# A change to a kernel

A Trainium2 kernel in raw Bass. Each change is traced through the code before it is run; then its result is given, and at the end why.

## The inputs

The reference program's inputs, by name, type and shape:

~~~text
L0_attn_x: float32 [8, 1024, 256]
L0_attn_w_down_q: float32 [128, 256]
L0_attn_w_down_kv: float32 [128, 256]
L0_attn_w_up_q: float32 [1024, 128]
L0_attn_w_up_k: float32 [1024, 128]
L0_attn_w_up_v: float32 [1024, 128]
L0_attn_w_out: float32 [256, 1024]
L0_attn_ln_scale: float32 [256]
L0_attn_ln_bias: float32 [256]
L0_ffn_gate_W: float32 [256, 8]
L0_ffn_W1: float32 [8, 256, 128]
L0_ffn_b1: float32 [8, 128]
L0_ffn_W2: float32 [8, 128, 256]
L0_ffn_b2: float32 [8, 256]
L0_ffn_Ws1: float32 [256, 128]
L0_ffn_bs1: float32 [128]
L0_ffn_Ws2: float32 [128, 256]
L0_ffn_bs2: float32 [256]
L0_ffn_route_scale: float32 []
~~~

## The kernel

This version passes the check below. Parts that the changes do not touch are left out, as marked.

~~~python
import concourse.bass as bass
from concourse import mybir
from contextlib import ExitStack
class Once:
    def __init__(self, eng):
        self.eng, self.seen = eng, {}
    def wait_ge(self, sem, value):
        if self.seen.get(sem.name, 0) < value:
            self.eng.wait_ge(sem, value)
            self.seen[sem.name] = value
class Signal:
    def __init__(self, sem, by=1, begun=0):
        self.sem, self.by, self.at, self.n = sem, by, {}, begun
    def expect(self, keys):
        for key in keys:
            self.n += self.by
            self.at[key if isinstance(key, tuple) else (key,)] = self.n
        return self
    def __call__(self, *key):
        return self.sem, self.at[key]
    def past(self, *key):
        return self.sem, self.at.get(key, 0)
class Banks:
    def __init__(self, n, uses):
        self.of = {use: i % n for i, use in enumerate(uses)}
        self.before = {use: uses[i - n] if i >= n else None for i, use in enumerate(uses)}
def macaron_kernel(nc, a, out):
    fp32, fp32r, bf16 = mybir.dt.float32, mybir.dt.float32r, mybir.dt.bfloat16
    ALU, ACT, AX = mybir.AluOpType, mybir.ActivationFunctionType, mybir.AxisListType
    NB, S, D = 8, 1024, 256
    T = S // 128
    E, H = 8, 128
    NE = E + 1
    G = 2 * E + 1
    GK = 32 + G
    GF0 = 64
    NP = 8
    GP = 2
    NPT = 6
    NAT = 4
    NH = 4
    NX = 3
    EPS = 1e-5
    SCALE = 0.125
    BIG = 3.0e38
    LAG = 3
    AHEAD = 3
    def rows(x, b):
        return x[b * S:(b + 1) * S, :].rearrange("(i p) d -> p i d", p=128)
    x1 = nc.dram_tensor("x1", [NB * S, D], fp32, kind="Internal").ap()
    x2 = nc.dram_tensor("x2", [NB * S, D], fp32, kind="Internal").ap()
    ctx = ExitStack()
    X0 = ctx.enter_context(nc.sbuf_tensor("X0", [128, T, D], fp32))
    Y0 = ctx.enter_context(nc.sbuf_tensor("Y0", [128, T, D], fp32))
    XS = ctx.enter_context(nc.sbuf_tensor("XS", [128, T, D], fp32))
    ident = ctx.enter_context(nc.sbuf_tensor("ident", [128, 128], fp32))
    lns = ctx.enter_context(nc.sbuf_tensor("lns", [128, 4], fp32))
    WD = [ctx.enter_context(nc.sbuf_tensor(x, [128, 2 * 128], fp32)) for x in ("WDq", "WDkv")]
    WU = [ctx.enter_context(nc.sbuf_tensor(x, [128, S], fp32)) for x in ("WQ", "WK")]
    gWp = ctx.enter_context(nc.sbuf_tensor("gWp", [128, 2, 128], fp32r))
    b2s = ctx.enter_context(nc.sbuf_tensor("b2s", [GK, D], fp32r))
    sel, desc = (ctx.enter_context(nc.sbuf_tensor(x, [n, E], fp32)) for x, n in (("sel", 2 * E), ("desc", 128)))
    rsc, b1 = (ctx.enter_context(nc.sbuf_tensor(x, [128, n], fp32)) for x, n in (("rsc", 1), ("b1", NE)))
    ahead = Signal(ctx.enter_context(nc.semaphore("ahead")), 16).expect(range(5))
    def once():
        return [("stats", i) for i in range(4)] + [("spread", 0), None, None] + [("norm", i) for i in range(4)]
    counts = {}
    def ffn(tag, src, dst, second, held):
        with ExitStack() as local:
            def sb(name, shape, dt):
                return local.enter_context(nc.sbuf_tensor(tag + name, shape, dt))
            def sig(name, by=1):
                before = counts.get(name)
                counts[name] = now = Signal(before.sem if before else ctx.enter_context(nc.semaphore("f" + name)), by,
                                            before.n if before else 0)
                return now
            W2h, W2l = sb("W2h", [128, NE * D], fp32r), sb("W2l", [128, NE * D], fp32r)
            W1h, W1l = sb("W1h", [128, NE, 2, H], fp32r), sb("W1l", [128, NE, 2, H], fp32r)
            gWf = sb("gWf", [128, 2 * E], fp32)
            LT = sb("LT", [2 * E, S], fp32)
            GB = [sb(f"GB{i}", [128, E, 512], fp32) for i in range(2)]
            W1f, W2f = (g[:, :, :].rearrange("p e n -> p (e n)")[:, 0:NE * 2 * H] for g in GB)
            b2f = sb("b2f", [GK, D], fp32)
            XB = [X0, XS, sb("XB2", [128, T, D], fp32)]
            XH = [sb(f"XH{i}", [128, 2, S], fp32r) for i in range(2)]
            XL = [sb(f"XL{i}", [128, 2, S], fp32r) for i in range(2)]
            ST, MV, RS = sb("ST", [128, T, 6], fp32), sb("MV", [128, T, 2], fp32), sb("RS", [128, T], fp32)
            HALF = sb("HALF", [128, T], fp32)
            EG, SC = sb("EG", [128, T * E], fp32), sb("SC", [128, T, E], fp32)
# ... lines 90 to 92 left out
            DN, WA, WB = sb("DN", [128, T], fp32), sb("WA", [128, T], fp32), sb("WB", [128, T], fp32)
            GF = sb("GF", [128, T, E], fp32)
            G2 = sb("G2", [128, T, GF0 + E], fp32r)
            GT = [sb(f"GT{i}", [GK, S], fp32r) for i in range(2)]
            GR = [sb(f"GR{i}", [GF0 + E, S], fp32) for i in range(2)]
            GD = [nc.dram_tensor(f"{tag}GD{i}", [E, S], fp32, kind="Internal").ap() for i in range(2)]
            HB = [sb(f"HB{i}", [128, 512], fp32) for i in range(NH)]
            GF32 = [sb(f"GF32{i}", [128, 512], fp32) for i in range(NH)]
            GH = [sb(f"GH{i}", [128, 512], fp32r) for i in range(NH)]
            GL = [sb(f"GL{i}", [128, 512], fp32r) for i in range(NH)]
            PO = local.enter_context(nc.psum_tensor(tag + "PO", [128, 1024], fp32))
            PS = [local.enter_context(nc.psum_tensor(f"{tag}PS{i}", [128, 512], fp32)) for i in range(2)]
            PM = [local.enter_context(nc.psum_tensor(f"{tag}PM{i}", [128, 512], fp32)) for i in range(4)]
            units = [(b, t, e) for b in range(NB) for t in range(2) for e in range(NE)]
            N = len(units)
            last_unit = {b: 18 * b + 17 for b in range(NB)}
            def prepare(b):
                normed = [s and (s[0], b, 0, s[1]) for s in once()] if b or not second else []
                picks = [("pick", b, i) for i in range(8)]
                return (normed + [None] + [("turn", b, t, c) for t in range(2) for c in range(2)] + [None]
                        + [("logit", b, t) for t in range(2)] + [None, ("choose", b)] + picks
                        + [None] * 4 + [("gates", b)])
            def after():
                again = [s and (s[0], NB, r, s[1]) for r in range(2) for s in once()]
                return [None] * (2 * LAG + 2) + [("next", 0), None, None] + again if not second else []
            order, first = [], prepare(0)
# ... lines 119 to 121 left out
            for n in range(N + LAG):
                if n < N:
                    b, t, e = units[n]
                    if t == 0 and e == 0:
                        order += ready
                        ready = prepare(b + 1) if b + 1 < NB else after()
# ... lines 128 to 139 left out
            def named(*names):
                return [step for step in order if step[0] in names]
# ... lines 142 to 149 left out
            dve_w = sig("wd").expect(["w1"])
            stats = sig("stats").expect([s[1:3] for s in named("spread")])
            means = sig("means").expect([s[1:3] for s in named("spread")])
            scales = sig("scales", 2).expect([s[1:3] for s in named("spread")])
            normed = sig("normed").expect([s[1:3] for s in named("norm") if s[3] == 3])
            turned, high, low = (sig(x).expect([s[1:] for s in named("turn")]) for x in ("turned", "high", "low"))
            logits, logit_out = sig("logits").expect(halves), sig("logito").expect(halves)
            lined, sigm, picked = sig("lined").expect(batches), sig("sigm").expect(batches), sig("picked", 26).expect(batches)
            gate_t, gate_out = sig("gatet").expect(halves), sig("gateo", 2).expect(halves)
            landed = [sig(f"gd{t}", 16).expect(batches) for t in range(2)]
            spread = [[sig(f"gb{t}{e}", 16).expect(batches) for e in range(E)] for t in range(2)]
            upped, acted = sig("up").expect(range(N)), sig("acted").expect(range(N))
            gated = sig("gated").expect([n for n in range(N) if units[n][2] < E])
# ... lines 163 to 166 left out
            def gate_ready(n):
                return gated(n) if units[n][2] < E else acted(n)
# ... lines 169 to 172 left out
            def freed(use):
                if use[0] == "turn":
                    return low(*use[1:])
                if use[0] == "up":
                    return acted(use[1])
                if use[0] == "logit":
                    return logit_out(*use[1:])
                if use[0] == "choose":
                    return sigm(use[1])
                return gate_out(use[1], use[2])
            def tensor(pe):
                def take(ring, use):
                    if ring.before[use]:
                        pe.wait_ge(*freed(ring.before[use]))
                    return ring.of[use]
                for step in order:
# ... lines 189 to 239 left out
                    elif name == "down":
# ... lines 241 to 245 left out
                        for i in range(4):
                            o, tok = PO[:, i * D:(i + 1) * D], slice(i * 128, (i + 1) * 128)
                            if n and e == 0 and i % 2 == 0:
                                before = units[n - 1]
                                pe.wait_ge(*added(before[0], before[1], i // 2))
                            pe.eng.matmul(o, GH[n % NH][:, tok], W2h[:, cols], start=e == 0 and i % 2 == 0, stop=False,
                                          skip_group_check=True)
                            pe.eng.matmul(o, GH[n % NH][:, tok], W2l[:, cols], start=False, stop=False, skip_group_check=True)
# ... lines 254 to 319 left out
            def vector(dve):
                def then(ins):
                    ins.then_inc(picked.sem)
                    then.done += 1
                    dve.wait_ge(picked.sem, then.done)
                then.done = picked(0)[1] - 26
                def wide_of(x):
                    return x[:, :].unsqueeze(2).broadcast_to([128, T, E])
                descending = desc[:, :].unsqueeze(1).broadcast_to([128, T, E])
                for step in order:
# ... lines 330 to 335 left out
                    elif name in ("stats", "spread", "norm"):
                        _, b, r, i = step
                        X = Y0 if r else X0 if b == NB else XB[b % NX]
                        if name == "stats":
                            if b == NB:
                                dve.wait_ge(*(normed(NB, 0) if r else fetched(0)))
# ... lines 342 to 345 left out
                            if i == 3:
                                ins.then_inc(stats.sem)
                        elif name == "spread":
                            dve.wait_ge(*stats(b, r))
                            for k in range(T):
                                ins = dve.eng.bn_aggr(MV[:, k, :], ST[:, k, :])
# ... lines 352 to 414 left out
                    elif name == "gate":
                        n = step[1]
                        b, t, e = units[n]
                        if e < E:
                            dve.wait_ge(*acted(n))
                            dve.wait_ge(*spread[t][e](b))
                            dve.wait_ge(*low_h.past(n - NH))
                            dve.eng.tensor_tensor(GF32[n % NH][:, :], HB[n % NH][:, :], GB[t][:, e, :],
# ... lines 423 to 433 left out
            def gpsimd(pool):
# ... lines 435 to 447 left out
                for step in order:
                    name = step[0]
                    if name == "spread":
                        _, b, r, _ = step
                        pool.wait_ge(*means(b, r))
                        pool.eng.tensor_scalar(RS[:, :], MV[:, :, 1], EPS, None, ALU.add).then_inc(scales.sem)
                        pool.wait_ge(scales.sem, scales(b, r)[1] - 1)
                        pool.eng.tensor_tensor(RS[:, :], RS[:, :], HALF[:, :], ALU.pow).then_inc(scales.sem)
                    elif name == "w2":
                        pool.wait_ge(*act_w("w2"))
                        pool.wait_ge(*seconds("w2"))
                        if not second:
                            pool.eng.tensor_tensor(b2s[32:GK, :], b2f[32:GK, :], b2s[32:GK, :], ALU.subtract).then_inc(pool_w.sem)
                            pool.wait_ge(*pool_w("b2"))
                        pool.eng.tensor_tensor(W2l[:, :], W2f, W2h[:, :], ALU.subtract).then_inc(pool_w.sem)
                        pool.wait_ge(*pool_w("w2"))
                    elif name == "split":
                        n = step[1]
                        pool.wait_ge(*high_h(n))
                        pool.wait_ge(*downed.past(n - NH))
                        pool.eng.tensor_tensor(GL[n % NH][:, :], GF32[n % NH][:, :], GH[n % NH][:, :],
                                               ALU.subtract).then_inc(low_h.sem)
            def sync(sp):
                def load(b):
                    sp.wait_ge(*stored[b % NX].past(b - NX))
                    sp.eng.dma_start(XB[b % NX][:, :, :], rows(src, b)).then_inc(loaded[b % NX].sem, 16)
                if not second:
                    load(0)
                    for x, name in ((ident, "ident"), (gWf, "gate"), (sel, "sel"), (rsc, "rs"), (desc, "desc"), (b1, "b1")):
                        sp.eng.dma_start(x[:, :], a[name]).then_inc(small.sem, 16)
                sp.eng.dma_start(W1f, a["W1"]).then_inc(firsts.sem, 16)
                if not second:
                    sp.eng.dma_start(b2f[:, :], a["b2"]).then_inc(seconds.sem, 16)
                sp.eng.dma_start(W2f, a["W2"]).then_inc(seconds.sem, 16)
                for sem, count in held:
                    sp.wait_ge(sem, count)
                for b in range(1, NX):
                    load(b)
                for step in order:
                    name = step[0]
                    if name == "gates":
                        _, b = step
                        for t in range(2):
                            sl = slice(t * 512, (t + 1) * 512)
                            if b == 0:
                                sp.wait_ge(*(pool_w("w2") if t else dve_w("w1")))
                            sp.wait_ge(gate_out.sem, gate_out(b, t)[1] - 1)
                            for e in range(E):
                                sp.wait_ge(*spread[t][e].past(b - 2))
                            sp.eng.dma_start(GD[b % 2][:, sl], GR[b % 2][GF0:GF0 + E, sl]).then_inc(landed[t].sem, 16)
                        for t in range(2):
                            sl = slice(t * 512, (t + 1) * 512)
                            sp.wait_ge(*landed[t](b))
                            for e in range(E):
                                if b:
                                    sp.wait_ge(*gated(18 * (b - 1) + 9 * t + e))
                                line = GD[b % 2][e:e + 1, sl].broadcast_to([128, 512])
                                sp.eng.dma_start(GB[t][:, e, :], line).then_inc(spread[t][e].sem, 16)
                    elif name == "down":
                        b, t, e = units[step[1]]
                        if t == 1 and e == NE - 1:
                            sp.wait_ge(*added(b, 1, 1))
                            sp.eng.dma_start(rows(dst, b), XB[b % NX][:, :, :]).then_inc(stored[b % NX].sem, 16)
                            if b + NX < NB:
                                load(b + NX)
                    elif name == "next":
                        for x, source in ((lns, "ln"), (WD[0], "wdq"), (WD[1], "wdkv"), (WU[0], "wq"), (WU[1], "wk")):
                            sp.eng.dma_start(x[:, :], a[source]).then_inc(ahead.sem, 16)
                        sp.wait_ge(*stored[0](0))
                        sp.wait_ge(*stored[(NB - 2) % NX](NB - 2))
                        sp.eng.dma_start(X0[:, :, :], rows(dst, 0)).then_inc(fetched.sem, 16)
                for b in range(NB - NX, NB - 1 if not second else NB):
                    sp.wait_ge(*stored[b % NX](b))
            launch(tensor, scalar, vector, gpsimd, sync)
            return [stored[(NB - 1) % NX](NB - 1)]
    def launch(tensor, scalar, vector, gpsimd, sync):
        with nc.Block() as block:
            @block.tensor
            def _(eng):
                tensor(Once(eng))
            @block.scalar
            def _(eng):
                scalar(Once(eng))
            @block.vector
            def _(eng):
                vector(Once(eng))
            @block.gpsimd
            def _(eng):
                gpsimd(Once(eng))
            @block.sync
            def _(eng):
                sync(Once(eng))
    def attention(src, dst, held):
        with ExitStack() as local:
            def sb(name, shape, dt):
                return local.enter_context(nc.sbuf_tensor("at" + name, shape, dt))
            def sig(name, by=1):
                return Signal(ctx.enter_context(nc.semaphore("at" + name)), by)
            WV, WO = sb("WV", [128, S], fp32), sb("WO", [128, NP * D], fp32)
            COS, SIN = sb("COS", [128, S], fp32), sb("SIN", [128, S], fp32)
            ones = sb("ones", [128, 64], fp32)
            XB, Y = [X0, XS], Y0
            ST, MV, RS = sb("ST", [128, T, 6], fp32), sb("MV", [128, T, 2], fp32), sb("RS", [128, T], fp32)
            HALF, NG = sb("HALF", [128, T], fp32), sb("NG", [128, T], fp32)
            A, B = sb("A", [128, 2 * T], fp32), sb("B", [128, 2 * T], fp32)
            C = [[sb(f"CQ{i}", [128, S], fp32), sb(f"CKV{i}", [128, S], fp32)] for i in range(2)]
            HT = sb("HT", [128, 2, 512], fp32)
            U = sb("U", [128, 2, S], fp32)
            R = [sb(f"R{i}", [128, 512], fp32) for i in range(2)]
            VT = [sb(f"VT{i}", [128, 512], fp32) for i in range(2)]
            QH, QL, KH, KL = ([sb(f"{x}{i}", [128, S], fp32r) for i in range(2)] for x in ("QH", "QL", "KH", "KL"))
            SH = [sb(f"SH{t}", [128, 2, 512], fp32) for t in range(2)]
            V = [sb(f"V{i}", [128, T, 128], fp32) for i in range(2)]
            PT = [sb(f"PT{i}", [128, 2, 512], fp32) for i in range(NPT)]
            R, VT = R + [PT[1][:, h, :] for h in range(2)], VT + [PT[2][:, h, :] for h in range(2)]
            ACC = [sb(f"ACC{i}", [128, 2, 512], fp32) for i in range(3)]
            RSUM, RQ = [sb(f"RSUM{i}", [128, S], fp32) for i in range(2)], sb("RQ", [128, 2, 16], fp32)
            RI = sb("RI", [128, 16], fp32)
            RD = [nc.dram_tensor(f"atRD{i}", [2, S], fp32, kind="Internal").ap() for i in range(2)]
            AT = sb("AT", [128, NAT, S], fp32)
            NM = sb("NM", [128, 2, 2, 4, 2], fp32)
            MC, ML = sb("MC", [128, 2, 2, 4], fp32), [sb(f"ML{t}", [8, 128], fp32) for t in range(2)]
            MD = [nc.dram_tensor(f"atMD{i}", [2, 2 * 512], fp32, kind="Internal").ap() for i in range(2)]
            PO = local.enter_context(nc.psum_tensor("atPO", [128, 512], fp32))
            PS = [local.enter_context(nc.psum_tensor(f"atPS{i}", [128, 2, 512], fp32)) for i in range(3)]
            OT = local.enter_context(nc.psum_tensor("atOT", [128, 512], fp32))
            HI = [slice(0, 64), slice(64, 128)]
            NN = NB * NP
            PER = 8
            begin, early, late, end = ((0, 0), {}), ((0, 1), {}), ((1, 0), {}), ((1, 1), {})
            def at(table, m, period, *steps):
                (tick, _), steps_of = table
                steps_of.setdefault(2 * (PER * (m - 1) + period) + tick, []).extend(steps)
            TURNS = [(-21, late), (-20, late), (-17, early), (-17, late), (-9, early), (-9, late), (-8, early), (-8, late)]
            for m in range(NN):
                b, p = divmod(m, NP)
                if p == 0:
                    names = ("turn", "latent")
                    uses = [(name, b, t, i) for t in range(2) for name in names for i in range(2)]
                    if b == 0:
                        uses = [(name, b, t, i) for name in names for t in range(2) for i in range(2)]
                    for (period, table), use in zip(TURNS, uses):
                        at(table if b else early, m, period if b else -7, use)
                    if b:
                        for i in range(4):
                            at(end, m, -40 + i, ("stats", b, i))
                        for k in range(T):
                            at(end, m, -33 + k, ("norm", b, k))
                        at(end, m, -36, ("spread", b))
                for k, (i, t) in enumerate(((0, 0), (1, 0), (1, 1), (0, 1))):
                    at(early, m, k - 6, ("raise", m, i, t))
                    at(end, m, k - 5, ("rotate", m, i, t))
                at(end, m, -1, ("high", m, 1))
                at(early, m, 0, ("high", m, 0))
                at(end, m, 0, ("klow", m))
                at(early, m, 1, ("value", m, 0))
                at(end, m, 1, ("qlow", m))
                at(early, m, 6, ("value", m, 1))
                for t in range(2):
                    at(begin, m, 5 + 4 * t, ("minus", m, t))
                    at(late, m, 5 + 4 * t, ("row", m, t))
                    at(early, m, 6 + 4 * t, ("shift", m, t))
                    at(late, m, 14 + 4 * t, ("sum", m, t))
                if m < NN - 1:
                    at(end, m, 19, ("invert", m))
                    at(end, m, 20, ("inverse", m))
                    at(end, m, 21, ("broadcast", m))
                    at(begin, m, 23, ("divide", m, 0), ("divide", m, 1))
                if p % GP == GP - 1:
                    for u, (period, table) in enumerate([(24, early), (24, late), (27, late), (28, late)]):
                        at(table, m, period, ("outward", m, u))
                if p == NP - 1:
                    for u, period in enumerate((25, 26, 28, 30)):
                        at(end, m, period, ("store", b, u))
                        if b + 2 < NB:
                            at(end, m, period + 3 - u // 2, ("load", b + 2, u))
            at(end, NN - 4, 0, ("next", 0))
            for i in range(4):
                at(end, NN - 4, 3 + i, ("stats", NB, i))
            for k in range(T):
                at(end, NN - 4, 10 + k, ("norm", NB, k))
            at(end, NN - 4, 7, ("spread", NB))
            def tile(name, x):
                n, r = divmod(x, 2 * T)
                return [(name, n, r // T, r % T)] if 0 <= n < NN else []
            def most_of(x):
                n, r = divmod(x + 14, 2 * T)
                return [("most", n, r // 2, r % 2)] if 0 <= n < NN else []
            def others_of(x):
                return [step for (tick, _), table in (begin, early, late, end) if tick == x % 2 for step in table.pop(x, [])]
            order = []
            for x in range(-42, 2 * PER * (NN + 4), 3):
                order += tile("score", x) + most_of(x) + tile("fill", x + 2) + tile("score", x + 1)
                order += others_of(x) + tile("attend", x - 1)
                order += [step for step in tile("gather", x - 1) if step[3] % 4 and step[1:3] + (step[3] // 4,) != (NN - 1, 1, 1)]
                order += most_of(x + 1) + tile("score", x + 2) + most_of(x + 2)
                if x % T == T - 1:
                    order += tile("fill", x + 3) + tile("attend", x) + others_of(x + 1) + tile("fill", x + 4) + tile("attend", x + 1)
                else:
                    order += tile("fill", x + 3) + others_of(x + 1) + tile("fill", x + 4) + tile("attend", x) + tile("attend", x + 1)
                order += [step for i in range(2) for step in tile("gather", x + i)
                          if step[3] % 4 and step[1:3] + (step[3] // 4,) != (NN - 1, 1, 1)] + others_of(x + 2)
            assert not any(table for _, table in (begin, early, late, end))
            def events(*names):
                return [step[1:] for step in order if step[0] in names]
            def filler(j):
                return 2 if j % 4 == 3 else j % 2
            SEQ = {(0, 0): 0, (1, 0): 1, (1, 1): 2, (0, 1): 3}
            def swap_of(n, i, t):
                at_ = SEQ[i, t]
                before = [x for x, y in SEQ.items() if y == (at_ - 2) % 4][0]
                if n == 0:
                    return at_, None
                if n == 1 and at_ < 2:
                    return at_, (0, *[x for x, y in SEQ.items() if y == at_][0])
                return at_ % 2, (n, *before) if at_ >= 2 else (n - 1, *before)
            heads, halves = [(n,) for n in range(NN)], [(n, t) for n in range(NN) for t in range(2)]
            ups, outs = sig("w1", 16).expect(range(2)), sig("w2", 16).expect(range(2))
            loaded = [sig(f"ld{u}", 16).expect(range(1, NB)) for u in range(4)]
            stored = [sig(f"st{u}", 16).expect(range(NB)) for u in range(4)]
            made = sig("made").expect(range(2))
            stats, means = (sig(x).expect(events("spread")) for x in ("stats", "means"))
            scales = sig("scales").expect([(b, k) for b, in events("spread") for k in range(11 if b < NB else 4)])
            normed = sig("normed").expect(events("spread"))
            fetched = sig("fetched", 16).expect(range(1))
            turned, hidden = (sig(x).expect(events("turn")) for x in ("turned", "hidden"))
            latent, latent_out = (sig(x).expect(events("latent")) for x in ("latent", "latento"))
            raised, raw, cosine = (sig(x).expect(events("raise")) for x in ("raised", "raw", "cosine"))
            swapped = [sig(f"swap{k}", 32).expect([s for s in events("raise") if swap_of(*s)[0] == k]) for k in range(4)]
            rotated = sig("rotated").expect(events("rotate"))
            high = sig("high").expect(events("high"))
            qlow, klow = (sig(x).expect(events(x)) for x in ("qlow", "klow"))
            valued, value_out = (sig(x).expect(events("value")) for x in ("valued", "valueo"))
            most, most_out = (sig(x).expect(events("most")) for x in ("most", "mosto"))
            minus = sig("minus").expect(halves)
            row, row_out = sig("row").expect(halves), sig("rowo").expect(halves)
            written = sig("written", 16).expect(halves)
            shift = [sig(f"shift{t}", 16).expect(heads) for t in range(2)]
            filled = [sig(f"filled{i}").expect([s for s in events("fill") if filler(s[2]) == i]) for i in range(3)]
            score, grown = (sig(x).expect(events("score")) for x in ("score", "grown"))
            attended, attend_out = sig("attended").expect(events("attend")), sig("attendo").expect(halves)
            gathered = sig("gathered").expect(events("gather"))
            summed, sum_out = sig("sum").expect(halves), sig("sumo").expect(halves)
            columns, inverse, lines = sig("columns", 64).expect(heads), sig("inverse", 2).expect(heads), sig("lines", 32).expect(heads)
            broadcast = sig("broadcast", 32).expect(heads)
            ended = sig("ended").expect([(t, x) for t in range(2) for x in ("inverse", "divided")])
            divided = sig("divided").expect(halves)
            outward, added = (sig(x).expect(events("outward")) for x in ("outward", "added"))
            def group(n):
                return n - n % GP + GP - 1
            def acc(n, t, half):
                return (2 * (2 * n + t) + half) % 3
            def summed_before(n, t, half):
                use = 2 * (2 * n + t) + half - 3
                return summed.past(use // 4, use // 2 % 2)
            def earlier(n, t, j, by):
                k = (2 * n + t) * T + j - by
                return (k // T // 2, k // T % 2, k % T) if k >= 0 else None
            others = [s for s in order if s[0] in ("turn", "latent", "raise", "value", "row", "sum", "outward")]
            first = others[:12]
            assert [s[0] for s in first] == ["turn"] * 4 + ["latent"] * 4 + ["raise"] * 4
            room = {use: PS[i // 2 % 3][:, i % 2, :] for i, use in enumerate(first)}
            other_before = dict(zip(first[6:], first))
            other_before.update(zip(others[13:-4], others[12:]))
            room.update({use: PS[i // 2][:, i % 2, :] for i, use in enumerate(others[-4:])})
            assert others[-4:] == [("outward", NN - 1, u) for u in range(4)]
            def place(use):
                return room.get(use, OT[:, :])
            def buffer(b, t):
                return PT[0] if (b, t) == (0, 1) else HT
            FREED = {"turn": hidden, "latent": latent_out, "raise": cosine, "value": value_out,
                     "row": row_out, "outward": added,
                     "sum": lambda n, t: sum_out(n, t) if n < NN - 1 else ended(t, "inverse")}
            ring = Banks(3, [s for s in order if s[0] in ("score", "most")])
            def tensor(pe):
                def free(use):
                    before = other_before.get(use)
                    if before:
                        pe.wait_ge(*FREED[before[0]](*before[1:]))
                def take(use):
                    before = ring.before[use]
                    if before:
                        pe.wait_ge(*(grown if before[0] == "score" else most_out)(*before[1:]))
                    else:
                        for i in (2 * ring.of[use] + 6, 2 * ring.of[use] + 7):
                            pe.wait_ge(*FREED[first[i][0]](*first[i][1:]))
                    return PS[ring.of[use]]
                for step in order:
                    name = step[0]
                    if name == "turn":
                        _, b, t, c = step
                        free(step)
                        if b:
                            pe.wait_ge(*normed(b))
                        pe.wait_ge(*ahead(4))
                        o = place(step)
                        for i in range(4):
                            ins = pe.eng.transpose(o[:, i * 128:(i + 1) * 128],
                                                   Y[:, 4 * t + i, c * 128:(c + 1) * 128], ident[:, :])
                        ins.then_inc(turned.sem)
                    elif name == "latent":
                        _, b, t, i = step
                        free(step)
                        pe.wait_ge(*hidden(b, t, 1))
                        for c in range(2):
                            ins = pe.eng.matmul(place(step), WD[i][:, c * 128:(c + 1) * 128], buffer(b, t)[:, c, :],
                                                start=c == 0, stop=c == 1)
                        ins.then_inc(latent.sem)
                    elif name == "raise":
                        _, n, i, t = step
                        b, p = divmod(n, NP)
                        free(step)
                        pe.wait_ge(*latent_out(b, 1, 1))
                        pe.wait_ge(*ahead(4))
                        for c in range(2):
                            ins = pe.eng.matmul(place(step)[HI[c], :], WU[i][:, p * 128 + 64 * c:p * 128 + 64 * c + 64],
                                                C[b % 2][i][:, t * 512:(t + 1) * 512], start=True, stop=True)
                        ins.then_inc(raised.sem)
                    elif name == "value":
                        _, n, t = step
                        b, p = divmod(n, NP)
                        free(step)
                        pe.wait_ge(*latent_out(b, 1, 1))
                        pe.wait_ge(*outs(1))
                        for i in range(4):
                            for c in range(2):
                                tok = (4 * t + i) * 128 + 64 * c
                                ins = pe.eng.matmul(OT[HI[c], i * 128:(i + 1) * 128], C[b % 2][1][:, tok:tok + 64],
                                                    WV[:, p * 128:(p + 1) * 128], start=True, stop=True)
                        ins.then_inc(valued.sem)
                    elif name == "most":
                        _, n, q, t = step
                        bank = take(step)
                        pe.wait_ge(*high(n, 1))
                        pe.wait_ge(*high(n, 0))
                        for h in range(2):
                            ins = pe.eng.matmul(bank[:, h, :], QH[n % 2][HI[h], q * 128:(q + 1) * 128],
                                                KH[n % 2][HI[h], t * 512:(t + 1) * 512], start=True, stop=True)
                        ins.then_inc(most.sem)
                    elif name == "row":
                        _, n, t = step
                        free(step)
# ... lines 790 to 792 left out
                    elif name == "score":
# ... lines 794 to 801 left out
                        pairs = ((KL[n % 2], QH[n % 2]), (KH[n % 2], QL[n % 2]), (KH[n % 2], QH[n % 2]))
                        for k, (kk, q) in enumerate(pairs):
                            for h in range(2):
                                ins = pe.eng.matmul(bank[:, h, :], kk[HI[h], keys], q[HI[h], sl], start=False, stop=k == 2,
                                                    skip_group_check=True)
                        ins.then_inc(score.sem)
                    elif name == "attend":
                        _, n, t, j = step
                        pe.wait_ge(*value_out(n, j // 4))
                        if j == 0 and (n or t):
                            pe.wait_ge(*(attend_out(n, 0) if t else attend_out(n - 1, 1)))
                        pe.wait_ge(*grown(n, t, j))
# ... lines 814 to 818 left out
                    elif name == "sum":
                        _, n, t = step
                        free(step)
                        pe.wait_ge(*made(1))
                        if n == NN - 1:
                            pe.wait_ge(*gathered(n, t, 3 if t else T - 1))
                            parts = [ACC[acc(n, t, half)] for half in range(2 - t)]
                            if t:
                                pe.wait_ge(*grown(n, t, T - 1))
                                parts += [PT[((2 * n + t) * T + j) % NPT] for j in range(4, T)]
                            for x, part in enumerate(parts):
                                for h in range(2):
                                    ins = pe.eng.matmul(OT[HI[h], :], ones[:, :], part[:, h, :], start=x == 0, stop=x == len(parts) - 1)
# ... lines 832 to 840 left out
                    elif name == "outward":
                        _, n, u = step
                        p = n % NP
                        free(step)
                        if n < NN - 1:
                            pe.wait_ge(*divided(n, u // 2))
                        else:
# ... lines 848 to 859 left out
            def scalar(act):
                for step in order:
                    name = step[0]
                    if name == "norm":
                        _, b, k = step
                        X = X0 if b == NB else XB[b % 2]
# ... lines 866 to 893 left out
                    elif name == "row":
# ... lines 895 to 897 left out
                        act.eng.activation(ML[t][:, :], OT[0:8, 0:128], ACT.Copy).then_inc(row_out.sem)
                    elif name == "fill" and filler(step[3]) < 2:
                        _, n, t, j = step
                        before = ring.before[("score", n, t, j)]
# ... lines 902 to 904 left out
                    elif name == "score":
# ... lines 906 to 912 left out
                        act.eng.activation(PT[k % NPT][:, :, :], PS[ring.of[step]][:, :, :], ACT.Exp, scale=SCALE).then_inc(grown.sem)
                    elif name == "attend":
                        _, n, t, j = step
                        if j == T - 1:
# ... lines 917 to 919 left out
                            act.eng.activation(AT[:, n % NAT, t * 512:(t + 1) * 512], PO[:, :], ACT.Copy).then_inc(attend_out.sem)
                    elif name == "sum" and step[1] < NN - 1:
                        _, n, t = step
                        act.wait_ge(*summed(n, t))
                        act.wait_ge(*divided.past(n - 2, t))
                        act.eng.activation(RSUM[n % 2][:, t * 512:(t + 1) * 512], OT[:, :], ACT.Copy).then_inc(sum_out.sem)
            def vector(dve):
                for step in order:
                    name = step[0]
                    if name == "stats":
                        _, b, i = step
                        X = X0 if b == NB else XB[b % 2]
# ... lines 932 to 934 left out
                        if i == 3:
                            ins.then_inc(stats.sem)
                    elif name == "spread":
                        _, b = step
                        dve.wait_ge(*stats(b))
                        dve.wait_ge(*scales.past(b - 1, 10))
                        for k in range(T):
# ... lines 942 to 966 left out
                    elif name == "most":
# ... lines 968 to 970 left out
                        dve.eng.tensor_reduce(NM[:, q // 4, :, q % 4, t], PS[ring.of[step]][:, :, :], AX.X, ALU.max, negate=True).then_inc(most_out.sem)
                    elif name == "fill" and filler(step[3]) == 2:
                        _, n, t, j = step
                        before = ring.before[("score", n, t, j)]
# ... lines 975 to 977 left out
                    elif name == "minus":
# ... lines 979 to 981 left out
                        dve.eng.tensor_reduce(MC[:, t, :, :], NM[:, t, :, :, :], AX.X, ALU.min, negate=False).then_inc(minus.sem)
                    elif name == "sum" and step[1] == NN - 1:
                        _, n, t = step
                        sums, o = (x[:, t * 512:(t + 1) * 512] for x in (RSUM[n % 2], AT[:, n % NAT, :]))
# ... lines 986 to 1009 left out
            def gpsimd(pool):
# ... lines 1011 to 1013 left out
                for step in order:
                    name = step[0]
                    if name == "spread":
                        _, b = step
                        one, two = slice(0, T), slice(T, 2 * T)
                        mean, var = MV[:, :, 0], MV[:, :, 1]
                        def then(k, ins):
                            ins.then_inc(scales.sem)
                            pool.wait_ge(*scales(b, k))
# ... lines 1023 to 1052 left out
                    elif name == "klow":
# ... lines 1054 to 1056 left out
                        pool.eng.tensor_tensor(KL[n % 2][:, :], U[:, 1, :], KH[n % 2][:, :], ALU.subtract).then_inc(klow.sem)
                    elif name == "gather":
                        _, n, t, j = step
                        k = (2 * n + t) * T + j
# ... lines 1061 to 1067 left out
            def sync(sp):
                def load(b, u):
                    some = slice(2 * u, 2 * u + 2)
                    sp.wait_ge(*stored[u].past(b - 2))
                    sp.eng.dma_start(XB[b % 2][:, some, :], rows(src, b)[:, some, :]).then_inc(loaded[u].sem, 16)
                for x, name in ((COS, "cos"), (SIN, "sin")):
                    sp.eng.dma_start(x[:, :], a[name]).then_inc(ups.sem, 16)
                for x, name in ((WV, "wv"), (WO, "wo")):
                    sp.eng.dma_start(x[:, :], a[name]).then_inc(outs.sem, 16)
                for sem, count in held:
                    sp.wait_ge(sem, count)
                for u in range(4):
                    load(1, u)
                for step in order:
                    name = step[0]
# ... lines 1083 to 1123 left out
                    elif name == "store":
# ... lines 1125 to 1127 left out
                        sp.eng.dma_start(rows(dst, b)[:, some, :], XB[b % 2][:, some, :]).then_inc(stored[u].sem, 16)
                    elif name == "load":
                        _, b, u = step
                        load(b, u)
                    elif name == "next":
                        for u in range(4):
# ... lines 1134 to 1136 left out
            return [stored[u](NB - 1) for u in range(4)]
    held = ffn("f1", a["x"], x1, False, [])
    held = attention(x1, x2, held)
    ffn("f2", x2, out, True, held)
def _tables(np):
    inv = 1.0 / 10000.0 ** (np.arange(0, 64, 2, dtype=np.float32) / 64)
    freqs = np.outer(np.arange(1024, dtype=np.float32), inv)
    cos = np.concatenate([np.cos(freqs), np.cos(freqs)], -1)[:, ::2]
    sin = np.concatenate([np.sin(freqs), np.sin(freqs)], -1)[:, ::2]
    dim = np.arange(128) % 64 // 2
    sign = np.where(np.arange(128) % 2 == 0, -1.0, 1.0).astype(np.float32)
    return cos[:, dim].T.astype(np.float32), (sin[:, dim].T * sign[:, None]).astype(np.float32)
def kernel(**inputs):
# ... lines 1150 to 1158 left out
    def chunks(w):
        return w.reshape(-1, 128, w.shape[1]).transpose(1, 0, 2).reshape(128, -1)
# ... lines 1161 to 1187 left out
    for name, x in arrays.items():
        x = np.ascontiguousarray(x)
        maps["in_" + name] = x
        args[name] = nc.dram_tensor("in_" + name, x.shape, _mybir.dt.from_np(x.dtype), kind="ExternalInput").ap()
    out = nc.dram_tensor("out_0", (8192, 256), _mybir.dt.float32, kind="ExternalOutput").ap()
# ... lines 1193 to 1196 left out
~~~

## The check

Each version is built for the chip and then run in the instruction-level simulator with its race detector on. The run must end, and the outputs must be finite and agree with the reference within bounds. A version can fail by a data race, a semaphore race, a deadlock, NaN or inf, wrong values, a read of memory that it has not written, or a refusal by the build. The simulator fills memory that was never written with NaN and refuses most reads of bytes that still belong to an earlier tile.

## Change 1, to the kernel above

~~~diff
--- before.py
+++ after.py
@@ -614,13 +614,13 @@
                     at(end, m, 21, ("broadcast", m))
                     at(begin, m, 23, ("divide", m, 0), ("divide", m, 1))
                 if p % GP == GP - 1:
-                    for u, (period, table) in enumerate([(24, early), (24, late), (27, late), (28, late)]):
+                    for u, (period, table) in enumerate([(24, late), (31, early), (31, late), (32, early)]):
                         at(table, m, period, ("outward", m, u))
                 if p == NP - 1:
-                    for u, period in enumerate((25, 26, 28, 30)):
+                    for u, period in enumerate((27, 31, 32, 32)):
                         at(end, m, period, ("store", b, u))
                         if b + 2 < NB:
-                            at(end, m, period + 3 - u // 2, ("load", b + 2, u))
+                            at(end, m, period + 4, ("load", b + 2, u))
             at(end, NN - 4, 0, ("next", 0))
             for i in range(4):
                 at(end, NN - 4, 3 + i, ("stats", NB, i))
@@ -633,20 +633,20 @@
             def most_of(x):
                 n, r = divmod(x + 14, 2 * T)
                 return [("most", n, r // 2, r % 2)] if 0 <= n < NN else []
+            def gathers(attends):
+                return [("gather",) + s[1:] for s in attends if s[3] % 4 and s[1:3] + (s[3] // 4,) != (NN - 1, 1, 1)]
             def others_of(x):
                 return [step for (tick, _), table in (begin, early, late, end) if tick == x % 2 for step in table.pop(x, [])]
-            order = []
+            order, held = [], []
             for x in range(-42, 2 * PER * (NN + 4), 3):
                 order += tile("score", x) + most_of(x) + tile("fill", x + 2) + tile("score", x + 1)
-                order += others_of(x) + tile("attend", x - 1)
-                order += [step for step in tile("gather", x - 1) if step[3] % 4 and step[1:3] + (step[3] // 4,) != (NN - 1, 1, 1)]
+                order += others_of(x) + held + tile("attend", x - 1)
+                order += gathers(held + tile("attend", x - 1))
                 order += most_of(x + 1) + tile("score", x + 2) + most_of(x + 2)
-                if x % T == T - 1:
-                    order += tile("fill", x + 3) + tile("attend", x) + others_of(x + 1) + tile("fill", x + 4) + tile("attend", x + 1)
-                else:
-                    order += tile("fill", x + 3) + others_of(x + 1) + tile("fill", x + 4) + tile("attend", x) + tile("attend", x + 1)
-                order += [step for i in range(2) for step in tile("gather", x + i)
-                          if step[3] % 4 and step[1:3] + (step[3] // 4,) != (NN - 1, 1, 1)] + others_of(x + 2)
+                now, held = tile("attend", x), tile("attend", x + 1)
+                if x % T < T - 1:
+                    now, held = now + held, []
+                order += tile("fill", x + 3) + others_of(x + 1) + tile("fill", x + 4) + now + gathers(now) + others_of(x + 2)
             assert not any(table for _, table in (begin, early, late, end))
             def events(*names):
                 return [step[1:] for step in order if step[0] in names]
~~~

### Trace

1. Hunks in order.
 - Outward table: (24 early, 24 late, 27 late, 28 late) becomes (24 late, 31 early, 31 late, 32 early). This touches OT/PS use order, AT reads, `added`.
 - Store periods: (25, 26, 28, 30) become (27, 31, 32, 32). This touches XB[b%2] and `stored[u]`.
 - Load periods: `period + 3 - u // 2` becomes `period + 4`. This touches XB[b%2] and `loaded[u]`.
 - New helper `gathers`. The order loop carries one attend in `held` into the next trip when x % 8 == 7. This touches PT, PO, ACC and the order of attend and gather.

2. Positions in the order. `2 * (PER * (m - 1) + period) + tick` gives key 16(m-1)+2·period+tick, with tick 0 for begin/early and 1 for late/end. Write M for the last head of batch b (M = 8b+7) and give keys as offsets from 16M.
 - Outward: old 32, 33, 39, 41; new 33, 46, 47, 48.
 - Stores: old 35, 37, 41, 45; new 39, 47, 49, 49.
 - Loads: old 41, 43, 45, 49; new 47, 55, 57, 57.
 - Keys are consumed in rising order, `others_of(x)`, `(x+1)`, `(x+2)`, and at an odd key the late list precedes the end list.

3. Does `held` lose or misplace an attend? x is a multiple of 3, so x = 15 has x%8 = 7. The new order is fill 18, others 16, fill 19, attend 15, gather 15, others 17. The next trip is score 18, score 19, others 18, attend 16, attend 17, gathers of 16 and 17. Attend 16 has j = 0 and no gather. Attend order stays rising, so `attended` counts match. Scores 18 and 19 use PT[0] and PT[1], last used by 12 and 13, whose attends and gathers are earlier in the order. At x = 1023 (1023%8 = 7) attend 1024 does not exist, so nothing remains held. First, middle and last trips close.

4. Does the local `held` list break the parameter `held` of `attention(src, dst, held)`? `order, held = [], []` rebinds it, and `sync` later runs `for sem, count in held: sp.wait_ge(sem, count)`. That closure sees the rebound name. After the last trips `held` is [] (x past 1023 gives empty tiles), so the loop runs zero times. The waits it carried are `[stored[(NB - 1) % NX](NB - 1)]` from the first ffn, the completion of the DRAM store of batch 7 to x1. That ffn's own closing loop covers only `range(NB - NX, NB - 1)`, batches 5 and 6, when not `second`.

5. Who else would order the store of x1 batch 7 against its read? Attention reads x1 batch 7 by `load(7, u)`, much later, after `stored[u](5)`. Its printed `load` waits only on `stored[u].past(b - 2)` of attention's own semaphores. `held` waits were placed before `load(1, u)`, so they covered all later loads. The removed wait is the only printed completion wait on ffn1's `stored[1]`, (8-1)%3 = 1, at batch 7. The Trainium skill's DMA page says that two DMAs through the same engine are not ordered and that a dependent DMA needs the first one's completion semaphore. So the x1 batch 7 read no longer waits on its write's own semaphore.

6. Is there an additional SBUF conflict behind that wait? Batch 7 in the ffn lives in XB[7%3] = XB[1] = XS. Attention has `XB, Y = [X0, XS], Y0`, and `load(1, u)` writes XB[1] = XS. For b = 1, `stored[u].past(-1)` is 0, so `Once` emits no wait. So `sp.eng.dma_start(XB[1][:, some, :], ...)` writes XS with no wait on ffn1's last store DMA, `rows(dst, 7)` from XS. The SP queue issues the store before these loads, with only four table loads (COS, SIN, WV, WO) between. The ffn's final SP waits are for batches 5 and 6. The write of XS and the store's read of XS are therefore unordered by any printed completion wait: a write after read across two DMAs. The Block boundary orders issue at most; nothing printed waits for that DMA's semaphore.

7. Could `held` be seen differently? Within `attention`, `held` is a single local variable; `sync` is nested inside it and reads it when `launch` calls it, after the loop has rebound it. The comprehension for `gathers` does not shadow it. So the wait is certainly dropped. Attention's return list is separate, so ffn2 keeps its own waits.

8. Do the moved loads create a cycle? Stats for batch b+2 are at m = M+9, period -40+i: offsets 49, 51, 53, 55. Load u = 1 is at 55, so DVE's stats 1 at 51 may wait for an SP load later in the order. Stats 1 needs that data. The OT chain then has raise(M+5) at 52 and 54, with sum(M+2, 1) at 53 between; sum at 53 needs `cosine` of the raise at 52 through `FREED`. A PSUM read with multiply points to DVE, which sits at stats 51. If SP issues the swap DMA of the raise at 54 before the load at 55, the engines stop. The SP raise branch, the stats wait and the cosine line are left out, so this remains possible, not shown.

9. AT: head M+3 reuses the slot of M-1 at 16·3+7 = 55, after outward at 48, so PE order is consistent. The final assertion on `others[-4:]` holds: sum of head 63 is at offsets 13 and 21, before outward at 33. These close, apart from the hidden lines 848–859.

10. Weighing. The dropped `held` wait is certain on every schedule: the XS load of batch 1 has no wait on the last x1 store from XS, at the very start of attention. A possible deadlock from loads placed after stats would arise only at batch 2's stats, during head 10 or so, and rests on unseen lines. The first fault met is forecast to be a data race on XS.

Verdict before the run: it fails with a data race (chance of passing: 3 in 100).

### Result

The version deadlocked.

~~~text
DeadlockException: Deadlock detected!
simulate(): machine quiescent with 8 timeline(s) still parked — deadlock:
  Core 0: DVE waits for SP, SP waits for DVE.
  Core 0: DVE is stuck at I-31350 (BNStats, kernel.py:934): atld1 (Sem158) is 16 and must be >= 32. SP I-40104 (DMACopy, kernel.py:1072) would add 16, but comes 6 instructions after I-40096, where SP is stuck; 5 more instructions would add to it.
  Core 0: SP is stuck at I-40096 (EventSemaphore, just before kernel.py:1090): atraw (Sem176) is 48 and must be >= 49. DVE I-31354 (TensorTensor, kernel.py:952) would add 1, but comes 3 instructions after I-31350, where DVE is stuck; 207 more instructions would add to it.
  Core 0: PE is stuck at I-9454 (EventSemaphore, just before kernel.py:838): atcosine (Sem177) is 48 and must be >= 49. DVE I-31356 (TensorTensor, kernel.py:955) would add 1, but comes 4 instructions after I-31350, where DVE is stuck; 207 more instructions would add to it.
  Core 0: ACT is stuck at I-24915 (EventSemaphore, just before kernel.py:925): atsum (Sem204) is 19 and must be >= 20. PE I-9458 (Matmult, kernel.py:838) would add 1, but comes 4 instructions after I-9454, where PE is stuck; 108 more instructions would add to it.
  Core 0: PL is stuck at I-36593 (TensorTensor, kernel.py:1067): atsum (Sem204) is 19 and must be >= 20. PE I-9458 (Matmult, kernel.py:838) would add 1, but comes 4 instructions after I-9454, where PE is stuck; 108 more instructions would add to it.
~~~

## Trying a fix

Step 8 names the cycle: DVE's stats 1, offset 51, wants atld1 >= 32 from the load at 55. SP already stops at head 12's first raise, offset 52: atraw 49 comes from DVE after that stats. Steps 4 to 6 name a separate fault, the rebound `held`.

~~~diff
--- before.py
+++ after.py
@@ -621,5 +621,5 @@
                         at(end, m, period, ("store", b, u))
                         if b + 2 < NB:
-                            at(end, m, period + 4, ("load", b + 2, u))
+                            at(end, m, period + 1, ("load", b + 2, u))
             at(end, NN - 4, 0, ("next", 0))
             for i in range(4):
@@ -638,13 +638,13 @@
             def others_of(x):
                 return [step for (tick, _), table in (begin, early, late, end) if tick == x % 2 for step in table.pop(x, [])]
-            order, held = [], []
+            order, carried = [], []
             for x in range(-42, 2 * PER * (NN + 4), 3):
                 order += tile("score", x) + most_of(x) + tile("fill", x + 2) + tile("score", x + 1)
-                order += others_of(x) + held + tile("attend", x - 1)
-                order += gathers(held + tile("attend", x - 1))
+                order += others_of(x) + carried + tile("attend", x - 1)
+                order += gathers(carried + tile("attend", x - 1))
                 order += most_of(x + 1) + tile("score", x + 2) + most_of(x + 2)
-                now, held = tile("attend", x), tile("attend", x + 1)
+                now, carried = tile("attend", x), tile("attend", x + 1)
                 if x % T < T - 1:
-                    now, held = now + held, []
+                    now, carried = now + carried, []
                 order += tile("fill", x + 3) + others_of(x + 1) + tile("fill", x + 4) + now + gathers(now) + others_of(x + 2)
             assert not any(table for _, table in (begin, early, late, end))
~~~

Loads move to offsets 41, 49, 51 and 51, each after its store at 39, 47, 49 or 49 and before its stats at 49, 51, 53 or 55, also ahead of the raise at 52. The parameter `held` again carries the wait that guards XS and x1. No count or space changes. The later outward steps and carried attends ran only as far as this stop, so left-out waits on AT or `added` remain the main risk. Chance of passing: 84 in 100.

The patched version passed the check.

The run confirms that loads ahead of their stats clear the deadlock; the patched version was not run on a chip. The patch cures the fault, giving up most of the change's later loads: four periods behind the store become one. By the printed keys load 0 could have stayed at 47, since its stats are at 49, and loads 2 and 3 fit at 53, where the end list takes a load of batch b + 2 before its stats; no run tested that. No run moved the loads without the rename, so the need for the rename is not proven.

## Why change 1 failed

The deciding rule comes from the code and the message: an in-order queue stops for good when what it waits for lies, in another in-order queue, behind a step that waits for something later in the first queue. Before the change the load stood at offset 43, ahead of its stats. A chip would hang too: the Trainium skill's DMA page puts a DMA's semaphore wait on the issuing sequencer, and its PSUM page makes VectorE's queue strict FIFO.

The trace in hindsight. Step 8 reached this mechanism and left it as "possible, not shown", with SP held at the raise at 54, not the earlier one; step 10 then ranked steps 4 to 7 above it.

The printed code leaned further: three of four loads fall behind their stats (offsets 55, 57, 57 against 51, 53, 55, where u = 0 is safe). `swapped` carries 32 per raise, which suggests two DMAs, and SP takes steps in `order`. So two raises sit ahead of the load at 55.

The rebinding `order, held = [], []` does drop the printed waits, but step 10's race, forecast as the first fault met, assumed that nothing else orders the last ffn store. The effect of leaving `nc.Block()` was never established, so step 6's "The Block boundary orders issue at most" and its "therefore unordered" were unsupported. The run of change 1 went on to batch 2's stats and ended in a deadlock, with no race reported. The patched version restores the wait, so its pass settles nothing about the version without it. Whether a chip is safe without that wait is not settled here.

To carry over. When loads move later in a hand-built schedule shared by in-order queues, compute each load's key against its first consumer's and list the steps between them at which the loading queue waits, directly or through other engines, for something that the consuming engine does after that consumer. An inversion with such a step deserves more weight than a missing wait when what else orders the two accesses has not been traced.
